# A change to a kernel

A Trainium2 kernel in raw Bass. Each change is traced through the code before it is run; then its result is given, and at the end why.

## The kernel

This version passes the check below. Parts that the changes do not touch are left out, as marked.

~~~python
from contextlib import ExitStack
import concourse.bass as bass
from concourse import mybir
F32 = mybir.dt.float32
F32R = mybir.dt.float32r
ACT = mybir.ActivationFunctionType
ALU = mybir.AluOpType
AX_X = mybir.AxisListType.X
P = 128
SEQS, LEN = 2, 1024
TOKENS = SEQS * LEN
CH = 512
CHUNKS = TOKENS // CH
HALVES = LEN // CH
HEADS, HD = 16, 64
PAIRS = HEADS // 2
STEPS = SEQS * PAIRS
KT = LEN // P
TT = CH // P
EXPERTS = 16
EPAIRS = EXPERTS // 2
# ... lines 22 to 24 left out
MOE_W = {"wg": EPAIRS * P, "wu": EPAIRS * P, "wd": EPAIRS * P, "wc": HALO * P}
# ... lines 26 to 30 left out
SCALE = HD ** -0.5
CW = 128
LO = 32
W_QK = 2 * P
W_V = W_QK + P
# ... lines 36 to 38 left out
    def sb(self, name, shape, dt=F32):
        return self.ctx.enter_context(self.nc.sbuf_tensor(self.tag + name, shape, dt))
    def ps(self, name, shape):
        return self.ctx.enter_context(self.nc.psum_tensor(self.tag + name, shape, F32))
    def sem(self, name):
        return self.ctx.enter_context(self.nc.semaphore(self.tag + name))
class Const:
    pass
def tile(t):
    return slice(t * P, t * P + P)
def first_norm(nc, c, a, x, xn, eps, weights_t, moe_w, sel, head_w, s_in, s_in2, s_head):
    with ExitStack() as ctx:
        at = Place(nc, ctx)
# ... lines 52 to 74 left out
        norm, inverse = ([at.sb(f"{n}{i}", [P, TT]) for i in range(2)] for n in ("norm", "inv"))
# ... lines 76 to 79 left out
        s_fill, s_mean, s_cen, s_sq, s_var, s_sd, s_rs = (
            at.sem(n) for n in ("s_fill", "s_mean", "s_cen", "s_sq", "s_var", "s_sd", "s_rs"))
        s_spread, s_cur, s_logits, s_keep, s_lg, s_whi = (
            at.sem(n) for n in ("s_spread", "s_cur", "s_logits", "s_keep", "s_lg", "s_whi"))
# ... lines 84 to 92 left out
        with nc.Block() as block:
            @block.sync
            def _(sp):
                for i in range(2):
                    sp.dma_start(x[:, i, :], a["x"][:, i * CH:i * CH + CH]).then_inc(s_in, 16)
                sp.dma_start(c.ident[:, :], a["ident"]).then_inc(s_in, 16)
# ... lines 99 to 105 stand in the diff
                    sp.dma_start(t[:, :], a[n]).then_inc(s_raw, 16)
                sp.dma_start(sel_raw[:, :], a["sel"]).then_inc(s_raw, 16)
                for n, t in head_w.items():
                    sp.dma_start(t[:, :], a[n]).then_inc(s_head, 16)
            @block.gpsimd
            def _(pool):
# ... lines 112 to 132 left out
            def _(pe):
                pe.wait_ge(s_fill, 1)
                pe.wait_ge(s_in, 16 * 3)
                for first in (0, 2):
# ... lines 137 to 143 stand in the diff
                    for i in both:
                        pe.wait_ge(s_sq, i + 1)
                        for t in range(TT):
# ... lines 147 to 248 left out
def head_attention(nc, c, a, xn, w, s_head, mlp_w, s_mlp):
    BLK = 128
    BLOCKS = TOKENS // BLK
    GROUPS = 4
    G = 8
    PER_BLOCK = BLK // (GROUPS * G)
    TURNS = BLOCKS * PER_BLOCK
    with ExitStack() as ctx:
        at = Place(nc, ctx, "ha_")
        wq, wkv, wo = (w[n][:, :].rearrange("k (h n) -> k h n", n=P) for n in ("wq0", "wkv0", "wo0"))
# ... lines 259 to 264 left out
        total = [at.sb(f"total{i}", [P, GROUPS]) for i in range(4)]
        rtotal = [at.sb(f"rtotal{i}", [P, GROUPS]) for i in range(4)]
        ex = [at.sb(f"ex{i}", [P, GROUPS, P]) for i in range(4)]
        prob = [at.sb(f"prob{i}", [P, GROUPS, P]) for i in range(4)]
# ... lines 269 to 271 left out
        pj_ps = [at.ps(f"pj_ps{i}", [P, 4, BLK]) for i in range(2)]
        s_ps = [at.ps(f"s_ps{i}", [P, GROUPS, P]) for i in range(2)]
        v_ps, p_ps = at.ps("v_ps", [P, GROUPS, P]), at.ps("p_ps", [P, GROUPS, P])
        o_ps, y_ps = at.ps("o_ps", [P, GROUPS, G * PAIRS]), at.ps("y_ps", [P, BLK])
        s_pj, s_pjout = at.sem("s_pj"), at.sem("s_pjout")
# ... lines 277 to 293 left out
        with nc.Block() as block:
# ... lines 295 to 442 left out
            def _(pool):
                for t in range(TURNS):
                    if t >= 4:
                        pool.wait_ge(s_pturn, t - 3)
                    pool.wait_ge(s_rt, t + 1)
# ... lines 448 to 454 stand in the diff
        g_ps, u_ps, w_ps = ([at.ps(f"{n}{i}", [P, CH]) for i in range(2)] for n in ("g_ps", "u_ps", "w_ps"))
        y_ps, n_ps = at.ps("y_ps", [P, CH]), at.ps("n_ps", [P, CH])
        x_hi, x_lo = ([at.sb(f"xm_{part}{i}", [P, HALO + CH], F32R) for i in range(2)] for part in ("hi", "lo"))
        sg, su = ([at.sb(f"{n}{i}", [P, CH]) for i in range(2)] for n in ("sg", "su"))
        RING = 4
        h = [at.sb(f"h{i}", [P, CH]) for i in range(RING)]
        h_hi, h_lo = ([at.sb(f"h{i}{part}", [P, CH], F32R) for i in range(RING)] for part in ("hi", "lo"))
        own, gate, res, new = (at.sb(n, [P, CH]) for n in ("own", "gate", "res", "new"))
        centred, squares, rsquares = (at.sb(n, [P, CH]) for n in ("n1cen", "n1sq", "r1sq"))
        norm, inverse, rnorm, rclip, rinverse = (at.sb(n, [P, TT]) for n in ("n1norm", "n1inv", "r1norm", "r1clip", "r1inv"))
        s_g, s_u, s_w, s_sg, s_su, s_h, s_hhi, s_hlo, s_y = (
            at.sem(n) for n in ("s_g", "s_u", "s_w", "s_sg", "s_su", "s_h", "s_hhi", "s_hlo", "s_y"))
        s_xhi, s_xlo, s_w8, s_own, s_sum, s_gate, s_gated, s_new = (
# ... lines 468 to 480 stand in the diff
            return n // EPAIRS - 1, NORMS[slice(*NORMS_AT[n % EPAIRS])]
        def hi_lo(w, e):
            return [t[:, tile(e)] for t in moe_w[w]]
# ... lines 484 to 487 left out
        with nc.Block() as block:
            @block.tensor
            def _(pe):
                def product(to, w, e, k, cut, first, last):
                    hi, lo = hi_lo(w, e)
# ... lines 493 to 561 left out
            def _(act):
                act.activation(x_hi[0][:, :], xn[:, 0, :], ACT.Copy).then_inc(s_xhi, 1)
                for n in range(END):
# ... lines 565 to 582 left out
                    for name in names:
# ... lines 584 to 589 left out
                        elif name == "sd":
                            act.wait_ge(s_var, kn + 1)
                            act.activation(norm[:, :], n_ps[:, 0:TT], ACT.Sqrt, bias=eps[:, :]).then_inc(s_sd, 1)
                        elif name == "rsq":
                            act.wait_ge(s_xn, kn + 1)
                            act.activation(rsquares[:, :], xn[:, kn, now], ACT.Square).then_inc(s_rsq, 1)
# ... lines 596 to 601 stand in the diff
                dve.wait_ge(s_xhi, 1)
                dve.tensor_tensor(x_lo[0][:, :], xn[:, 0, :], x_hi[0][:, :].bitcast(F32), ALU.subtract).then_inc(s_xlo, 1)
                for n in range(END):
# ... lines 605 to 615 left out
                    for name in names:
# ... lines 617 to 636 left out
                        elif name == "rclip":
                            dve.wait_ge(s_rsd, kn + 1)
                            dve.tensor_scalar(rclip[:, :], rnorm[:, :], RMS_EPS, None, ALU.max).then_inc(s_rclip, 1)
                        elif name == "rrs":
                            dve.wait_ge(s_rclip, kn + 1)
                            dve.reciprocal(rinverse[:, :], rclip[:, :]).then_inc(s_rrs, 1)
                        elif name == "xr":
                            dve.wait_ge(s_gcol, 1)
# ... lines 645 to 650 stand in the diff
                        dve.wait_ge(s_w8, k + 1)
                        dve.tensor_tensor(own[:, :], xn[:, k, now], w_ps[0][:, :], ALU.mult).then_inc(s_own, 1)
            @block.gpsimd
            def _(pool):
                for n in range(END):
                    k, e = at_chunk(n)
                    t = n - 1
                    if 0 <= t < ALL:
                        r = t % RING
                        if t >= RING:
                            pool.wait_ge(s_y, t - RING + 1)
                        pool.wait_ge(s_hhi, t + 1)
                        pool.tensor_tensor(h_lo[r][:, :], h[r][:, :], h_hi[r][:, :].bitcast(F32), ALU.subtract)\
                            .then_inc(s_hlo, 1)
                    if e == 2 and k + 1 < CHUNKS:
# ... lines 666 to 980 stand in the diff
        w_hi = {n: at.sb(f"{n}_hi", list(t.shape), F32R) for n, t in raw.items()}
        w_lo = {n: at.sb(f"{n}_lo", list(t.shape), F32R) for n, t in raw.items()}
        x_hi, x_lo = (at.sb(n, [P, CH], F32R) for n in ("x_hi", "x_lo"))
        act_hi, act_lo = ([[at.sb(f"act{i}{m}{part}", [P, CH], F32R) for m in range(HT)] for i in range(3)]
                          for part in ("hi", "lo"))
        RING = 3
# ... lines 987 to 989 left out
        BANKS = 7
        bank = [at.ps(f"bank{i}", [P, CH]) for i in range(BANKS + 1)]
        s_hi_w, s_lo_w = at.sem("s_hi_w"), at.sem("s_lo_w")
        s_full = [at.sem(f"s_full{i}") for i in range(BANKS)]
        s_sg, s_t, s_a, s_hi, s_hi_a, s_lo = (at.sem(n) for n in ("s_sg", "s_t", "s_a", "s_hi", "s_hi_a", "s_lo"))
# ... lines 995 to 1000 left out
        def use(k, layer, m, second=0):
# ... lines 1002 to 1012 left out
        with nc.Block() as block:
# ... lines 1014 to 1019 left out
                def bank_free(b, n):
                    if n == 0:
                        return
                    k, layer, m, second = used((n - 1) * BANKS + b)
                    if layer:
                        pe.wait_ge(s_a, k * 2 * HT + (layer - 1) * HT + m + 1)
                    elif second:
                        pe.wait_ge(s_t, k * HT + m + 1)
                    else:
                        pe.wait_ge(s_sg, k * HT + m + 1)
# ... lines 1030 to 1098 left out
            def _(dve):
# ... lines 1100 to 1107 left out
                for k in range(CHUNKS + 1):
# ... lines 1109 to 1139 left out
                    for layer in (1, 2):
                        for m in range(HT):
# ... lines 1142 to 1148 left out
                            hi = act_hi[layer][m]
# ... lines 1150 to 1154 left out
            def _(sp):
                for k in range(CHUNKS):
                    sp.wait_ge(s_fin, k + 1)
                    sp.dma_start(out[:, k * CH:k * CH + CH], fin[:, :]).then_inc(s_store, 16)
                sp.wait_ge(s_store, 16 * CHUNKS)
def two_layers(nc, a, out):
    with ExitStack() as ctx:
# ... lines 1162 to 1168 stand in the diff
        c.cols = at.sb("cols", [P, 2 + 4 * HT + 1 + 1])
# ... lines 1170 to 1175 stand in the diff
        with ExitStack() as first_layer:
            one = Place(nc, first_layer)
            weights_t = one.sb("weights_t", [CW, CHUNKS, CH], F32R)
            moe_w = {n: [one.sb(f"{n}_{part}", [P, size], F32R) for part in ("hi", "lo")] for n, size in MOE_W.items()}
            sel = one.sb("sel", [CW, (EPAIRS + 1) * P], F32R)
            head_w = {n: one.sb("head_" + n, [P, size]) for n, size in HEAD_W.items()}
# ... lines 1182 to 1189 stand in the diff
    import concourse.bacc as bacc
    from concourse.bass_utils import run_bass_kernel_spmd
# ... lines 1192 to 1232 left out
    sel = np.zeros((CW, EPAIRS + 1, P), f)
    for e in range(EXPERTS):
        rows = [e, LO + e] if e < EXPERTS - 1 else [EXPERTS]
# ... lines 1236 to 1256 left out
~~~

## The check

Each version is built for the chip and then run in the instruction-level simulator with its race detector on. The run must end, and the outputs must be finite and agree with the reference within bounds. A version can fail by a data race, a semaphore race, a deadlock, NaN or inf, wrong values, a read of memory that it has not written, or a refusal by the build. The simulator fills memory that was never written with NaN and refuses most reads of bytes that still belong to an earlier tile.

## Change 1, to the kernel above

~~~diff
--- before.py
+++ after.py
@@ -99,7 +99,6 @@
                 for i in range(2, CHUNKS):
                     sp.dma_start(x[:, i, :], a["x"][:, i * CH:i * CH + CH]).then_inc(s_in2, 16)
                 sp.dma_start(c.cols[:, :], a["cols"]).then_inc(s_in2, 16)
-                sp.dma_start(c.diag[:, :], a["diag"]).then_inc(s_in2, 16)
                 sp.dma_start(rw[:, :], a["rw"]).then_inc(s_l, 16)
                 sp.dma_start(rb[:, :, :], a["rb"].rearrange("p (t n) -> p t n", t=TT)).then_inc(s_l, 16)
                 for n, t in raw.items():
@@ -137,7 +136,7 @@
                     both = (first, first + 1)
                     for i in both:
                         if i == 2:
-                            pe.wait_ge(s_in2, 16 * 4)
+                            pe.wait_ge(s_in2, 16 * 3)
                         if i >= 2:
                             pe.wait_ge(s_cur, i - 1)
                         pe.matmul(n_ps[i % 2][:, :], c.mean[:, :], x[:, i, :], start=True, stop=True).then_inc(s_mean, 1)
@@ -448,7 +447,7 @@
                     pool.tensor_tensor(prob[t % 4][:, :, :], ex[t % 4][:, :, :],
                                        rtotal[t % 4][:, :].unsqueeze(2).to_broadcast([P, GROUPS, P]), ALU.mult)\
                         .then_inc(s_norm, 1)
-def moe_ffn(nc, c, x, xn, xr, eps, weights_t, moe_w, sel):
+def moe_ffn(nc, c, x, xn, xr, xr_hi, xr_lo, eps, weights_t, moe_w, sel):
     with ExitStack() as ctx:
         at = Place(nc, ctx)
         gcol = at.sb("gcol", [P, 1])
@@ -468,13 +467,13 @@
             at.sem(n) for n in ("s_xhi", "s_xlo", "s_w8", "s_own", "s_sum", "s_gate", "s_gated", "s_new"))
         s_mean, s_cen, s_sq, s_var, s_sd, s_rs, s_spread, s_xn = (
             at.sem(n) for n in ("s_mean", "s_cen", "s_sq", "s_var", "s_sd", "s_rs", "s_spread", "s_xn"))
-        s_rsq, s_rvar, s_rsd, s_rclip, s_rrs, s_rspread, s_xr = (
-            at.sem(n) for n in ("s_rsq", "s_rvar", "s_rsd", "s_rclip", "s_rrs", "s_rspread", "s_xr"))
+        s_rsq, s_rvar, s_rsd, s_rclip, s_rrs, s_rspread, s_xr, s_xrhi, s_xrlo = (
+            at.sem(n) for n in ("s_rsq", "s_rvar", "s_rsd", "s_rclip", "s_rrs", "s_rspread", "s_xr", "s_xrhi", "s_xrlo"))
         s_gcol = at.sem("s_gcol")
         ALL = CHUNKS * EPAIRS
         NORMS = ("sum", "gate", "gated", "new", "mean", "cen", "sq", "var", "sd", "rs", "spread", "xn",
-                 "rsq", "rvar", "rsd", "rclip", "rrs", "rspread", "xr")
-        NORMS_AT = ((), (0, 2), (2, 4), (4, 7), (7, 10), (10, 13), (13, 16), (16, 19))
+                 "rsq", "rvar", "rsd", "rclip", "rrs", "rspread", "xr", "xr_hi", "xr_lo")
+        NORMS_AT = ((), (0, 2), (2, 4), (4, 7), (7, 10), (10, 13), (13, 16), (16, 21))
         def norms(n):
             if n < EPAIRS or n % EPAIRS == 0:
                 return 0, ()
@@ -596,6 +595,9 @@
                         elif name == "rsd":
                             act.wait_ge(s_rvar, kn + 1)
                             act.activation(rnorm[:, :], n_ps[:, 0:TT], ACT.Sqrt).then_inc(s_rsd, 1)
+                        elif name == "xr_hi":
+                            act.wait_ge(s_xr, kn + 1)
+                            act.activation(xr_hi[:, kn, :], xr[:, kn, :], ACT.Copy).then_inc(s_xrhi, 1)
             @block.vector
             def _(dve):
                 dve.tensor_scalar(gcol[:, :], c.cols[:, 1:2], 1.0, float(P) ** 0.5, ALU.add, ALU.mult).then_inc(s_gcol, 1)
@@ -645,6 +647,10 @@
                             dve.wait_ge(s_rspread, kn + 1)
                             dve.scalar_tensor_tensor(out=xr[:, kn, :], in0=xn[:, kn, now], scalar=gcol[:, :], in1=n_ps[:, :],
                                                      op0=ALU.mult, op1=ALU.mult).then_inc(s_xr, 1)
+                        elif name == "xr_lo":
+                            dve.wait_ge(s_xrhi, kn + 1)
+                            dve.tensor_tensor(xr_lo[:, kn, :], xr[:, kn, :], xr_hi[:, kn, :].bitcast(F32), ALU.subtract)\
+                               .then_inc(s_xrlo, 1)
                     if n < ALL and e == EPAIRS - 1:
                         if k:
                             dve.wait_ge(s_sum, k)
@@ -666,315 +672,335 @@
                         pool.wait_ge(s_xhi, k + 2)
                         pool.tensor_tensor(x_lo[(k + 1) % 2][:, :], xn[:, k + 1, :], x_hi[(k + 1) % 2][:, :].bitcast(F32),
                                            ALU.subtract).then_inc(s_xlo, 1)
-def attention(nc, c, a, xr):
+def attention(nc, c, a, xr, xr_hi, xr_lo):
     with ExitStack() as ctx:
         at = Place(nc, ctx)
-        w_cur = at.sb("w_cur", [P, 2, W_V])
-        wo_cur = at.sb("wo_cur", [P, 2, P])
-        q_a, k_a, q_b, k_b = (at.sb(n, [P, 2, 2, LEN], F32R) for n in ("q_a", "k_a", "q_b", "k_b"))
-        own_rows = [slice(0, HD), slice(HD, P)]
-        other_rows = [slice(HD, P), slice(0, HD)]
+        w_raw = at.sb("w_raw", [P, PAIRS, W_V])
+        w_hi, w_lo = (at.sb(n, [P, PAIRS, W_QK], F32R) for n in ("w_hi", "w_lo"))
+        wo = at.sb("wo", [P, PAIRS, P])
+        diag = at.sb("diag_all", [P, LEN])
+        q_hi, q_lo, k_hi, k_lo = (at.sb(n, [P, 2, LEN], F32R) for n in ("q_hi", "q_lo", "k_hi", "k_lo"))
+        q_max = at.sb("q_max", [P, LEN], F32R)
+        minus = at.sb("minus", [P, P], F32R)
         v_cur = at.sb("v_cur", [P, 2, KT, P])
-        RING = 8
-        prob = at.sb("prob", [P, RING, CH])
+        RING = 6
+        prob = at.sb("prob", [P, RING, 2, CH])
         acc = at.sb("acc", [P, HALVES, 2, CH])
         mx_part = at.sb("mx_part", [P, 2, KT, 2])
-        mx_row = at.sb("mx_row", [P, 2, KT])
-        rden = at.sb("rden", [P, HALVES, CH])
-        o_n = at.sb("o_n", [P, HALVES, CH])
-        st_ps, mx_ps, o_ps, pj_ps = (at.ps(n, [P, 2, CH]) for n in ("st_ps", "mx_ps", "o_ps", "pj_ps"))
-        s_qfill, s_kfill = at.sem("s_qfill"), at.sem("s_kfill")
-        s_w, s_wo = ([at.sem(f"{n}{i}") for i in range(2)] for n in ("s_w", "s_wo"))
-        s_pj = [at.sem(f"s_pj{i}") for i in range(2)]
-        s_st, s_exp, s_mx, s_mxr = (at.sem(n) for n in ("s_st", "s_exp", "s_mx", "s_mxr"))
-        s_pv, s_acc = at.sem("s_pv"), at.sem("s_acc")
-        s_hi, s_lo, s_v, s_row = (at.sem(n) for n in ("s_hi", "s_lo", "s_v", "s_row"))
-        s_den, s_rcp, s_on, s_out = (at.sem(n) for n in ("s_den", "s_rcp", "s_on", "s_out"))
+        mx_row = at.sb("mx_row", [P, 2, HD])
+        o_sum, rden, o_n = (at.sb(n, [P, HALVES, CH]) for n in ("o_sum", "rden", "o_n"))
+        st_ps = at.ps("st_ps", [P, 2, 2, CH])
+        mx_ps = at.ps("mx_ps", [P, 2, CH])
+        o_ps, pj_ps = at.ps("o_ps", [P, CH]), at.ps("pj_ps", [P, CH])
+        s_fill, s_rowfill, s_w, s_wo, s_whi, s_wlo = (
+            at.sem(n) for n in ("s_fill", "s_rowfill", "s_w", "s_wo", "s_whi", "s_wlo"))
+        s_pj = at.sem("s_pj")
+        s_st, s_exp, s_acc, s_pv = (at.sem(n) for n in ("s_st", "s_exp", "s_acc", "s_pv"))
+        s_mx, s_mxr, s_row, s_max = (at.sem(n) for n in ("s_mx", "s_mxr", "s_row", "s_max"))
+        s_hi, s_lo, s_v, s_den, s_osum, s_rcp, s_on, s_out = (
+            at.sem(n) for n in ("s_hi", "s_lo", "s_v", "s_den", "s_osum", "s_rcp", "s_on", "s_out"))
+        BATCHES = 8
+        ADDS = 14
+        RCPS = 4
         QK = (("qk", 0, 0), ("qk", 1, 0), ("qk", 1, 1), ("qk", 0, 1))
-        RCPS = 4
-        ADDS = 28
-        slots = [[] for _ in range(48)]
-        for place, u in zip((0, 4, 7, 11), QK):
-            slots[place].append(u)
-        for half, place in ((0, 27), (1, 3)):
-            slots[place].append(("den", half))
-            for n in range(RCPS):
-                slots[place + 1 + 2 * n].append(("rcp", half, n))
-            slots[place + 9].append(("norm", half))
-            slots[place + 12].append(("out", half))
-        for half, place in enumerate((17, 19)):
-            slots[place].append(("v", half))
-        for n, place in enumerate([i for i in range(9, 48) if i not in (30, 34, 35)][:32]):
-            slots[place].append(("mx", n))
-        for h, place in enumerate((36, 46)):
-            slots[place].append(("tr", h))
-        mx_tiles = [(h, i, 0) for h in range(2) for i in range(TT)]
-        mx_tiles += [(h, i, 1) for h in range(2) for i in range(TT)]
-        mx_tiles += [(h, i, keys) for h in range(2) for i in range(TT, KT) for keys in range(2)]
-        def stands(u, m):
-            if u[0] in ("qk", "v", "tr", "mx"):
-                return -1 <= m < STEPS - 1
-            return 0 <= m - u[1] < STEPS
-        turns = [(u, m) for m in range(-1, STEPS + 1) for slot in slots for u in slot
-                 if u[0] in ("qk", "v", "tr", "den", "out") and stands(u, m)]
+        BEFORE = (QK[0], QK[1], QK[2], ("tr", 1), ("out", 1), QK[3], ("v", 0), ("tr", 0))
+        AFTER = {1: ("den", 1), 2: ("out", 0), 5: ("den", 0), 6: ("v", 1)}
+        AHEAD = {**{u: 1 for u in QK}, ("v", 0): 1, ("v", 1): 1, ("tr", 0): 1, ("tr", 1): 0, ("den", 0): 0,
+                 ("den", 1): -1, ("out", 0): -1, ("out", 1): -1}
+        MX = [(i, keys) for first in (0, TT) for keys in range(2) for i in range(first, first + TT)]
+        def before(m, b):
+            q = m + AHEAD[BEFORE[b]]
+            return (q, BEFORE[b]) if 0 <= q < STEPS else None
+        def after(m, b):
+            if b not in AFTER:
+                return None
+            q = m + AHEAD[AFTER[b]]
+            return (q, AFTER[b]) if 0 <= q < STEPS else None
+        turns = [u for m in range(-1, STEPS + 1) for b in range(BATCHES) for u in (before(m, b), after(m, b)) if u]
         turn_of = {turn: n for n, turn in enumerate(turns)}
-        def bank(u, m):
-            n = turn_of[u, m]
-            return n % 2, n // 2
-        def here(slot, m):
-            return [u for u in slots[slot] if stands(u, m)]
+        def maximum(m, b, second):
+            n = 2 * (BATCHES * (m + 1) + b - 3) + second
+            return (n // 16, n % 16) if 0 <= n < 16 * STEPS else None
         def half_of(half):
             return slice(half * CH, half * CH + CH)
+        def rows(h):
+            return slice(HD * h, HD * h + HD)
+        def chunk(q, half):
+            return q // PAIRS * HALVES + half
         with nc.Block() as block:
             @block.sync
             def _(sp):
-                def load(p):
-                    if p >= 2:
-                        i, n = bank(("v", 1), p - 3)
-                        sp.wait_ge(s_pj[i], n + 1)
-                    sp.dma_start(w_cur[:, p % 2, :], a["w1"][p % PAIRS, :, :]).then_inc(s_w[p % 2], 16)
-                    if p >= 2:
-                        i, n = bank(("out", 1), p - 1)
-                        sp.wait_ge(s_pj[i], n + 1)
-                    sp.dma_start(wo_cur[:, p % 2, :], a["wo1"][p % PAIRS, :, :]).then_inc(s_wo[p % 2], 16)
-                for p in range(STEPS):
-                    load(p)
+                for p in range(PAIRS):
+                    sp.dma_start(w_raw[:, p, :], a["w1"][p, :, :]).then_inc(s_w, 16)
+                sp.wait_ge(s_fill, 1)
+                sp.dma_start(diag[0:KT, :], a["diag"]).then_inc(s_wo, 16)
+                sp.dma_start(diag[HD:HD + KT, :], a["diag"]).then_inc(s_wo, 16)
+                for p in range(PAIRS):
+                    sp.dma_start(wo[:, p, :], a["wo1"][p, :, :]).then_inc(s_wo, 16)
             @block.tensor
             def _(pe):
-                def pv(m, s):
-                    half, j = s // KT, s % KT
-                    pe.wait_ge(s_exp, 32 * m + 2 * s + 2)
-                    if j == 0 and m >= 1:
-                        pe.wait_ge(s_on, 2 * (m - 1) + half + 1)
-                    for h in range(2):
-                        mm = pe.matmul(o_ps[64 * h:64 * h + 64, half, :], v_cur[:, m % 2, j, HD * h:HD * h + HD],
-                                       prob[:, (2 * s + h) % RING, :], start=(j == 0), stop=(j == KT - 1),
-                                       skip_group_check=True)
-                    mm.then_inc(s_pv, 1)
-                def bank_free(u, m):
-                    n = turn_of[u, m] - 2
-                    if n < 0:
+                def bank_free(turn):
+                    if turn == 0:
                         return
-                    old, m_old = turns[n]
-                    if old[0] == "qk":
-                        pe.wait_ge(s_lo, 10 * (m_old + 1) + 2 * QK.index(old) + 2)
-                    elif old[0] == "tr":
-                        pe.wait_ge(s_lo, 10 * (m_old + 1) + 9 + old[1])
-                    elif old[0] == "v":
-                        pe.wait_ge(s_v, 2 * (m_old + 1) + old[1] + 1)
-                    elif old[0] == "den":
-                        pe.wait_ge(s_den, 2 * (m_old - old[1]) + old[1] + 1)
+                    q, u = turns[turn - 1]
+                    if u[0] == "qk":
+                        pe.wait_ge(s_lo, 4 * q + QK.index(u) + 1)
+                    elif u[0] == "tr":
+                        pe.wait_ge(s_max, 2 * q + u[1] + 1)
+                    elif u[0] == "v":
+                        pe.wait_ge(s_v, 2 * q + u[1] + 1)
+                    elif u[0] == "den":
+                        pe.wait_ge(s_den, 2 * q + u[1] + 1)
                     else:
-                        pe.wait_ge(s_out, 2 * (m_old - old[1]) + old[1] + 1)
-                def unit(u, m):
-                    nxt = (m + 1) % 2
-                    i, n = bank(u, m)
-                    bank_free(u, m)
-                    out = pj_ps[:, i, :]
+                        pe.wait_ge(s_out, 2 * q + u[1] + 1)
+                def unit(q, u):
+                    bank_free(turn_of[q, u])
+                    p = q % PAIRS
                     if u[0] == "qk":
                         _, t, half = u
-                        if u == QK[0]:
-                            pe.wait_ge(s_w[nxt], 16 * ((m + 1) // 2 + 1))
-                        mm = pe.matmul(out, w_cur[:, nxt, tile(t)], xr[:, (m + 1) // PAIRS * HALVES + half, :],
-                                       start=True, stop=True)
+                        if u == QK[0] and q < PAIRS:
+                            pe.wait_ge(s_wlo, q + 1)
+                        hi, lo = xr_hi[:, chunk(q, half), :], xr_lo[:, chunk(q, half), :]
+                        pe.matmul(pj_ps[:, :], w_hi[:, p, tile(t)], hi, start=True, stop=False)
+                        pe.matmul(pj_ps[:, :], w_hi[:, p, tile(t)], lo, start=False, stop=False)
+                        mm = pe.matmul(pj_ps[:, :], w_lo[:, p, tile(t)], hi, start=False, stop=True)
                     elif u[0] == "v":
-                        for i_v in range(TT):
-                            mm = pe.matmul(out[:, tile(i_v)], xr[:, (m + 1) // PAIRS * HALVES + u[1], tile(i_v)],
-                                           w_cur[:, nxt, W_QK:W_V], start=True, stop=True)
+                        for i in range(TT):
+                            mm = pe.matmul(pj_ps[:, tile(i)], xr[:, chunk(q, u[1]), tile(i)], w_raw[:, p, W_QK:W_V],
+                                           start=True, stop=True)
                     elif u[0] == "tr":
-                        pe.wait_ge(s_row, 2 * (m + 1) + u[1] + 1)
-                        mm = pe.transpose(out[0:KT, 0:P], mx_row[:, u[1], :], c.ident[:, :])
+                        pe.wait_ge(s_row, 2 * q + u[1] + 1)
+                        mm = pe.transpose(pj_ps[:, 0:P], mx_row[:, :, :].rearrange("p h i -> p (h i)"), c.ident[:, :])
                     elif u[0] == "den":
-                        q, half = m - u[1], u[1]
-                        pe.wait_ge(s_acc, ADDS * q + 14 * (half + 1))
+                        half = u[1]
+                        pe.wait_ge(s_acc, ADDS * q + 7 * (half + 1))
                         for h in range(2):
-                            mm = pe.matmul(out[64 * h:64 * h + 64, :], c.ones[:, 0:64], acc[:, half, h, :],
+                            mm = pe.matmul(pj_ps[rows(h), :], c.ones[:, 0:HD], acc[:, half, h, :],
                                            start=True, stop=True, skip_group_check=True)
                     else:
-                        q, half = m - u[1], u[1]
-                        pe.wait_ge(s_wo[q % 2], 16 * (q // 2 + 1))
+                        half = u[1]
+                        if q == 0 and half == 0:
+                            pe.wait_ge(s_wo, 16 * (2 + PAIRS))
                         pe.wait_ge(s_on, 2 * q + half + 1)
-                        mm = pe.matmul(out, wo_cur[:, q % 2, :], o_n[:, half, :], start=True, stop=True)
-                    mm.then_inc(s_pj[i], 1)
-                def maxima(n, m):
-                    h, i, keys = mx_tiles[n]
-                    nxt = (m + 1) % 2
-                    if n in (0, 8, 16):
-                        pe.wait_ge(s_lo, 10 * (m + 1) + {0: 4, 8: 6, 16: 8}[n])
-                    if n >= 2 or m >= 0:
-                        pe.wait_ge(s_mxr, 32 * (m + 1) + n - 1)
-                    pe.matmul(mx_ps[:, n % 2, :], q_a[:, nxt, h, tile(i)], k_a[:, nxt, h, half_of(keys)],
-                              start=True, stop=True).then_inc(s_mx, 1)
-                def beside(slot, m):
-                    for u in here(slot, m):
-                        if u[0] == "mx":
-                            maxima(u[1], m)
-                        elif u[0] not in ("rcp", "norm"):
-                            unit(u, m)
+                        mm = pe.matmul(pj_ps[:, :], wo[:, p, :], o_n[:, half, :], start=True, stop=True)
+                    mm.then_inc(s_pj, 1)
+                def maxima(q, n):
+                    i, keys = MX[n]
+                    if n in (0, 4, 8):
+                        pe.wait_ge(s_lo, 4 * q + {0: 2, 4: 3, 8: 4}[n])
+                    if n or q:
+                        pe.wait_ge(s_mxr, 16 * q + n)
+                    for h in range(2):
+                        mm = pe.matmul(mx_ps[:, h, :], q_hi[rows(h), q % 2, tile(i)], k_hi[rows(h), q % 2, half_of(keys)],
+                                       start=True, stop=True)
+                    mm.then_inc(s_mx, 1)
+                def scores(m, s):
+                    half, j = s // KT, s % KT
+                    if j == 0:
+                        pe.wait_ge(s_max, 2 * m + half + 1)
+                    if m or s >= 2:
+                        pe.wait_ge(s_exp, 16 * m + s - 1)
+                    st = st_ps[:, s % 2, :, :]
+                    for h in range(2):
+                        pe.matmul(st[:, h, :], k_hi[rows(h), m % 2, tile(j)], q_hi[rows(h), m % 2, half_of(half)],
+                                  start=True, stop=False)
+                    for h in range(2):
+                        pe.matmul(st[:, h, :], k_hi[rows(h), m % 2, tile(j)], q_lo[rows(h), m % 2, half_of(half)],
+                                  start=False, stop=False)
+                    for h in range(2):
+                        pe.matmul(st[:, h, :], k_lo[rows(h), m % 2, tile(j)], q_hi[rows(h), m % 2, half_of(half)],
+                                  start=False, stop=False)
+                    for h in range(2):
+                        mm = pe.matmul(st[:, h, :], minus[rows(h), :], q_max[rows(h), half_of(half)],
+                                       start=False, stop=True)
+                    mm.then_inc(s_st, 1)
+                def outputs(m, s):
+                    half, j = s // KT, s % KT
+                    if s == 0:
+                        pe.wait_ge(s_v, 2 * m + 2)
+                    if j == 0 and (m or half):
+                        pe.wait_ge(s_osum, 2 * m + half)
+                    pe.wait_ge(s_exp, 16 * m + s + 1)
+                    for h in range(2):
+                        mm = pe.matmul(o_ps[rows(h), :], v_cur[:, m % 2, j, rows(h)], prob[:, (16 * m + s) % RING, h, :],
+                                       start=(j == 0), stop=(j == KT - 1), skip_group_check=True)
+                    mm.then_inc(s_pv, 1)
                 for m in range(-1, STEPS + 1):
-                    own = 0 <= m < STEPS
-                    for s in range(16):
-                        half, j = s // KT, s % KT
-                        if own and s == 0:
-                            if m == 0:
-                                pe.wait_ge(s_kfill, 3)
-                            pe.wait_ge(s_v, 2 * m + 2)
-                        for h in range(2):
-                            if own:
-                                if s == 0:
-                                    pe.wait_ge(s_lo, 10 * m + 9 + h)
-                                if m or s or h:
-                                    pe.wait_ge(s_exp, 32 * m + 2 * s + h - 1)
-                                pe.matmul(st_ps[:, h, :], k_a[:, m % 2, h, tile(j)], q_a[:, m % 2, h, half_of(half)],
-                                          start=True, stop=False)
-                                pe.matmul(st_ps[:, h, :], k_b[:, m % 2, h, tile(j)], q_b[:, m % 2, h, half_of(half)],
-                                          start=False, stop=True).then_inc(s_st, 1)
-                            beside(3 * s + h, m)
-                        if s == 0 and m >= 1:
-                            pv(m - 1, 15)
-                        if s and own:
-                            pv(m, s - 1)
-                        beside(3 * s + 2, m)
+                    for b in range(BATCHES):
+                        first, second = maximum(m, b, 0), maximum(m, b, 1)
+                        if first:
+                            maxima(*first)
+                        if 0 <= m < STEPS:
+                            if m == 0 and b == 0:
+                                pe.wait_ge(s_fill, 2)
+                            scores(m, 2 * b)
+                            scores(m, 2 * b + 1)
+                        if second:
+                            maxima(*second)
+                        if before(m, b):
+                            unit(*before(m, b))
+                        last = 16 * m + 2 * b - 2
+                        if 0 <= last < 16 * STEPS:
+                            outputs(last // 16, last % 16)
+                            outputs(last // 16, last % 16 + 1)
+                        if after(m, b):
+                            unit(*after(m, b))
             @block.scalar
             def _(act):
+                def split(p):
+                    act.wait_ge(s_w, 16 * PAIRS)
+                    act.activation(w_hi[:, p, :], w_raw[:, p, 0:W_QK], ACT.Copy).then_inc(s_whi, 1)
+                def unit(q, u):
+                    if u[0] == "qk":
+                        _, t, half = u
+                        if u == QK[0] and q >= 2:
+                            act.wait_ge(s_st, 16 * (q - 1))
+                        act.wait_ge(s_pj, turn_of[q, u] + 1)
+                        act.activation((k_hi if t else q_hi)[:, q % 2, half_of(half)], pj_ps[:, :], ACT.Copy)\
+                           .then_inc(s_hi, 1)
+                    elif u[0] == "v":
+                        if u[1] == 0 and q >= 2:
+                            act.wait_ge(s_pv, 16 * (q - 1))
+                        act.wait_ge(s_pj, turn_of[q, u] + 1)
+                        act.activation(v_cur[:, q % 2, TT * u[1]:TT * u[1] + TT, :],
+                                       pj_ps[:, :].rearrange("p (t n) -> p t n", t=TT), ACT.Copy).then_inc(s_v, 1)
+                    elif u[0] == "den":
+                        half = u[1]
+                        if q:
+                            act.wait_ge(s_on, 2 * (q - 1) + half + 1)
+                        act.wait_ge(s_pj, turn_of[q, u] + 1)
+                        act.activation(rden[:, half, :], pj_ps[:, :], ACT.Copy).then_inc(s_den, 1)
+                def keep(q, half):
+                    if q:
+                        act.wait_ge(s_on, 2 * (q - 1) + half + 1)
+                    act.wait_ge(s_pv, 16 * q + KT * (half + 1))
+                    act.activation(o_sum[:, half, :], o_ps[:, :], ACT.Copy).then_inc(s_osum, 1)
+                split(0)
                 for m in range(-1, STEPS + 1):
-                    nxt = (m + 1) % 2
-                    for slot in range(48):
-                        s, h = slot // 3, slot % 3
-                        if 0 <= m < STEPS and h < 2:
-                            act.wait_ge(s_st, 32 * m + 2 * s + h + 1)
-                            if m or s >= 4:
-                                act.wait_ge(s_pv, 16 * m + s - 3)
-                                p = 16 * m + s - 4
-                                act.wait_ge(s_acc, ADDS * (p // 16) + 14 * (p % 16 // KT) + 2 * max(1, p % KT))
-                            act.activation(prob[:, (2 * s + h) % RING, :], st_ps[:, h, :], ACT.Exp, scale=SCALE)\
-                               .then_inc(s_exp, 1)
-                        for u in here(slot, m):
-                            if u[0] == "qk":
-                                _, t, half = u
-                                i, n = bank(u, m)
-                                if u == QK[0] and m >= 1:
-                                    act.wait_ge(s_st, 32 * m)
-                                act.wait_ge(s_pj[i], n + 1)
-                                cut = half_of(half)
-                                to = q_a if t == 0 else k_a
-                                for head in range(2):
-                                    rows = own_rows[head]
-                                    second = q_b[rows, nxt, head, cut] if t == 0 else k_a[other_rows[head], nxt, head, cut]
-                                    act.activation(to[rows, nxt, head, cut], pj_ps[rows, i, :], ACT.Copy)
-                                    act.activation(second, pj_ps[rows, i, :], ACT.Copy).then_inc(s_hi, 1)
-                            elif u[0] == "den":
-                                q, half = m - u[1], u[1]
-                                i, n = bank(u, m)
-                                if q:
-                                    act.wait_ge(s_on, 2 * (q - 1) + half + 1)
-                                act.wait_ge(s_pj[i], n + 1)
-                                act.activation(rden[:, half, :], pj_ps[:, i, :], ACT.Copy).then_inc(s_den, 1)
-                            elif u[0] == "v":
-                                i, n = bank(u, m)
-                                if u[1] == 0 and m >= 1:
-                                    act.wait_ge(s_pv, 16 * m)
-                                act.wait_ge(s_pj[i], n + 1)
-                                act.activation(v_cur[:, nxt, TT * u[1]:TT * u[1] + TT, :],
-                                               pj_ps[:, i, :].rearrange("p (t n) -> p t n", t=TT), ACT.Copy)\
-                                   .then_inc(s_v, 1)
+                    for b in range(BATCHES):
+                        if 0 <= m < STEPS:
+                            for s in (2 * b, 2 * b + 1):
+                                n = 16 * m + s
+                                act.wait_ge(s_st, n + 1)
+                                if n >= RING:
+                                    old = n - RING
+                                    act.wait_ge(s_pv, old + 1)
+                                    act.wait_ge(s_acc, ADDS * (old // 16) + 7 * (old % 16 // KT) + max(1, old % KT))
+                                act.activation(prob[:, n % RING, :, :], st_ps[:, s % 2, :, :], ACT.Exp, scale=SCALE)\
+                                   .then_inc(s_exp, 1)
+                        if before(m, b):
+                            unit(*before(m, b))
+                        if m == -1 and b < PAIRS - 1:
+                            split(b + 1)
+                        if b == 4 and 0 <= m < STEPS:
+                            keep(m, 0)
+                        if b == 0 and m >= 1:
+                            keep(m - 1, 1)
+                        if after(m, b):
+                            unit(*after(m, b))
             @block.vector
             def _(dve):
-                dve.memset(c.y[:, :], 0.0)
-                for h in range(2):
-                    d = dve.memset(q_b[other_rows[h], :, h, :].bitcast(F32), 0.0)
-                d.then_inc(s_qfill, 1)
+                def split(p):
+                    dve.wait_ge(s_whi, p + 1)
+                    dve.tensor_tensor(w_lo[:, p, :], w_raw[:, p, 0:W_QK], w_hi[:, p, :].bitcast(F32), ALU.subtract)\
+                       .then_inc(s_wlo, 1)
+                def low(q, u):
+                    _, t, half = u
+                    dve.wait_ge(s_hi, 4 * q + QK.index(u) + 1)
+                    hi, lo = (k_hi, k_lo) if t else (q_hi, q_lo)
+                    dve.tensor_tensor(lo[:, q % 2, half_of(half)], pj_ps[:, :], hi[:, q % 2, half_of(half)].bitcast(F32),
+                                      ALU.subtract).then_inc(s_lo, 1)
+                def spread_max(q, u):
+                    half = u[1]
+                    dve.wait_ge(s_pj, turn_of[q, u] + 1)
+                    dve.tensor_tensor(q_max[:, half_of(half)].rearrange("p (i n) -> p i n", i=TT),
+                                      pj_ps[:, 0:P].unsqueeze(1).to_broadcast([P, TT, P]),
+                                      diag[:, half_of(half)].rearrange("p (i n) -> p i n", i=TT), ALU.mult)\
+                       .then_inc(s_max, 1)
+                def add_out(q, u):
+                    half = u[1]
+                    if q % PAIRS:
+                        dve.wait_ge(s_out, 2 * (q - 1) + half + 1)
+                    dve.wait_ge(s_pj, turn_of[q, u] + 1)
+                    y = c.y[:, q // PAIRS * LEN + half * CH:q // PAIRS * LEN + half * CH + CH]
+                    if q % PAIRS:
+                        dve.tensor_tensor(y, pj_ps[:, :], y, ALU.add).then_inc(s_out, 1)
+                    else:
+                        dve.tensor_copy(y, pj_ps[:, :]).then_inc(s_out, 1)
+                def maxima(q, n):
+                    i, keys = MX[n]
+                    dve.wait_ge(s_mx, 16 * q + n + 1)
+                    dve.reduce_max(mx_part[:, :, i, keys:keys + 1], mx_ps[:, :, :], AX_X).then_inc(s_mxr, 1)
+                    if n in (7, 15):
+                        first = 0 if n == 7 else TT
+                        dve.wait_ge(s_mxr, 16 * q + n + 1)
+                        dve.reduce_max(mx_row[:, :, first:first + TT], mx_part[:, :, first:first + TT, :], AX_X)\
+                           .then_inc(s_row, 1)
+                def invert(q, half, first):
+                    if first == 0:
+                        dve.wait_ge(s_den, 2 * q + half + 1)
+                    for n in (first, first + 1):
+                        part = rden[:, half, tile(n)]
+                        dve.reciprocal(part, part).then_inc(s_rcp, 1)
+                def normalize(q, half):
+                    if q:
+                        dve.wait_ge(s_pj, turn_of[q - 1, ("out", half)] + 1)
+                    dve.wait_ge(s_osum, 2 * q + half + 1)
+                    dve.wait_ge(s_rcp, RCPS * (2 * q + half + 1))
+                    dve.tensor_tensor(o_n[:, half, :], o_sum[:, half, :], rden[:, half, :], ALU.mult).then_inc(s_on, 1)
+                dve.memset(mx_row[:, :, :], 0.0).then_inc(s_rowfill, 1)
+                dve.memset(mx_part[:, :, :, :], 0.0).then_inc(s_rowfill, 1)
+                split(0)
                 for m in range(-1, STEPS + 1):
-                    nxt = (m + 1) % 2
-                    for slot in range(48):
-                        for u in here(slot, m):
-                            if u[0] == "qk":
-                                _, t, half = u
-                                i, n = bank(u, m)
-                                cut = half_of(half)
-                                for h in range(2):
-                                    rows = own_rows[h]
-                                    dve.wait_ge(s_hi, 8 * (m + 1) + 2 * QK.index(u) + h + 1)
-                                    hi = (q_a if t == 0 else k_a)[rows, nxt, h, cut]
-                                    to = q_a[other_rows[h], nxt, h, cut] if t == 0 else k_b[rows, nxt, h, cut]
-                                    dve.tensor_tensor(to, pj_ps[rows, i, :], hi.bitcast(F32), ALU.subtract)\
-                                       .then_inc(s_lo, 1)
-                            elif u[0] == "tr":
-                                h = u[1]
-                                i, n = bank(u, m)
-                                if m == -1 and h == 0:
-                                    dve.wait_ge(s_qfill, 1)
-                                dve.wait_ge(s_pj[i], n + 1)
-                                first = other_rows[h].start
-                                dve.tensor_tensor(
-                                    q_b[first:first + KT, nxt, h, :].rearrange("p (i n) -> p i n", i=KT),
-                                    pj_ps[0:KT, i, 0:P].unsqueeze(1).to_broadcast([KT, KT, P]),
-                                    c.diag[:, :].rearrange("p (i n) -> p i n", i=KT), ALU.mult).then_inc(s_lo, 1)
-                            elif u[0] == "rcp":
-                                _, half, n = u
-                                q = m - half
-                                dve.wait_ge(s_den, 2 * q + half + 1)
-                                part = rden[:, half, tile(n)]
-                                dve.reciprocal(part, part).then_inc(s_rcp, 1)
-                            elif u[0] == "norm":
-                                half = u[1]
-                                q = m - half
-                                if q:
-                                    i, n = bank(("out", half), m - 1)
-                                    dve.wait_ge(s_pj[i], n + 1)
-                                dve.wait_ge(s_pv, 16 * q + KT * (half + 1))
-                                dve.wait_ge(s_rcp, RCPS * (2 * q + half + 1))
-                                dve.tensor_tensor(o_n[:, half, :], o_ps[:, half, :], rden[:, half, :], ALU.mult)\
-                                   .then_inc(s_on, 1)
-                            elif u[0] == "out":
-                                half = u[1]
-                                q = m - half
-                                i, n = bank(u, m)
-                                if q:
-                                    dve.wait_ge(s_out, 2 * (q - 1) + half + 1)
-                                dve.wait_ge(s_pj[i], n + 1)
-                                y = c.y[:, q // PAIRS * LEN + half * CH:q // PAIRS * LEN + half * CH + CH]
-                                dve.tensor_tensor(y, pj_ps[:, i, :], y, ALU.add).then_inc(s_out, 1)
-                            elif u[0] == "mx":
-                                n = u[1]
-                                h, i, keys = mx_tiles[n]
-                                if (i, keys) == (0, 0) and m >= 0:
-                                    dve.wait_ge(s_row, 2 * m + h + 1)
-                                dve.wait_ge(s_mx, 32 * (m + 1) + n + 1)
-                                dve.reduce_max(mx_part[:, h, i, keys:keys + 1], mx_ps[:, n % 2, :], AX_X)\
-                                   .then_inc(s_mxr, 1)
-                                if (i, keys) == (KT - 1, 1):
-                                    if m >= 0:
-                                        i_tr, n_tr = bank(("tr", h), m - 1)
-                                        dve.wait_ge(s_pj[i_tr], n_tr + 1)
-                                    dve.wait_ge(s_mxr, 32 * (m + 1) + n + 1)
-                                    dve.reduce_max(mx_row[:, h, :], mx_part[:, h, :, :], AX_X).then_inc(s_row, 1)
+                    for b in range(BATCHES):
+                        first, second = maximum(m, b, 0), maximum(m, b, 1)
+                        if first:
+                            if first == (0, 0):
+                                dve.wait_ge(s_rowfill, 2)
+                            maxima(*first)
+                        last_b = b - 1
+                        if last_b >= 0 and after(m, last_b) and AFTER[last_b][0] == "out":
+                            add_out(*after(m, last_b))
+                        at_b = before(m, b)
+                        if at_b and at_b[1][0] == "tr":
+                            if at_b == (0, ("tr", 0)):
+                                dve.wait_ge(s_wo, 16 * (2 + PAIRS))
+                            spread_max(*at_b)
+                        if second:
+                            maxima(*second)
+                        if at_b and at_b[1][0] == "qk":
+                            low(*at_b)
+                        if at_b and at_b[1][0] == "out":
+                            add_out(*at_b)
+                        if m == -1 and b < PAIRS - 1:
+                            split(b + 1)
+                        if b in (6, 7) and 0 <= m < STEPS:
+                            invert(m, 0, 2 * (b - 6))
+                        if b in (2, 3) and m >= 1:
+                            invert(m - 1, 1, 2 * (b - 2))
+                        if b == 7 and 0 <= m < STEPS:
+                            normalize(m, 0)
+                        if b == 3 and m >= 1:
+                            normalize(m - 1, 1)
             @block.gpsimd
             def _(pool):
-                for h in range(2):
-                    pool.memset(k_b[other_rows[h], :, h, :].bitcast(F32), 0.0).then_inc(s_kfill, 1)
-                pool.wait_ge(s_kfill, 2)
-                for h in range(2):
-                    first = other_rows[h].start
-                    d = pool.memset(k_b[first:first + KT, :, h, :].bitcast(F32), -1.0)
-                d.then_inc(s_kfill, 1)
+                pool.memset(diag[:, :], 0.0).then_inc(s_fill, 1)
+                pool.memset(minus[:, :].bitcast(F32), -1.0).then_inc(s_fill, 1)
                 for m in range(STEPS):
                     for s in range(16):
                         half, j = s // KT, s % KT
                         if j == 0:
                             continue
-                        for h in range(2):
-                            new, total = prob[:, (2 * s + h) % RING, :], acc[:, half, h, :]
-                            if j == 1:
-                                first = prob[:, (2 * s + h - 2) % RING, :]
-                                if m:
-                                    i, n = bank(("den", half), m - 1 + half)
-                                    pool.wait_ge(s_pj[i], n + 1)
-                            else:
-                                first = total
-                                pool.wait_ge(s_acc, ADDS * m + 14 * half + 2 * (j - 1) + h - 1)
-                            pool.wait_ge(s_exp, 32 * m + 2 * s + h + 1)
-                            pool.tensor_tensor(total, first, new, ALU.add).then_inc(s_acc, 1)
+                        new, total = prob[:, (16 * m + s) % RING, :, :], acc[:, half, :, :]
+                        if j == 1:
+                            old = prob[:, (16 * m + s - 1) % RING, :, :]
+                            if m:
+                                pool.wait_ge(s_pj, turn_of[m - 1, ("den", half)] + 1)
+                        else:
+                            old = total
+                            pool.wait_ge(s_acc, ADDS * m + 7 * half + j - 1)
+                        pool.wait_ge(s_exp, 16 * m + s + 1)
+                        pool.tensor_tensor(total, old, new, ALU.add).then_inc(s_acc, 1)
 def mlp_ffn(nc, c, x, xn, out, raw, s_mlp):
     with ExitStack() as ctx:
         at = Place(nc, ctx)
@@ -1162,7 +1188,6 @@
         at = Place(nc, ctx)
         c = Const()
         c.ident = at.sb("ident", [P, P])
-        c.diag = at.sb("diag", [KT, LEN])
         c.ones = at.sb("ones", [P, P])
         c.mean = at.sb("mean", [P, P])
         c.y = at.sb("y", [P, TOKENS])
@@ -1170,6 +1195,7 @@
         x = at.sb("x", [P, CHUNKS, CH])
         xn = at.sb("xn", [P, CHUNKS, HALO + CH])
         xr = at.sb("xr", [P, CHUNKS, CH])
+        xr_hi, xr_lo = (at.sb(n, [P, CHUNKS, CH], F32R) for n in ("xr_hi", "xr_lo"))
         eps = at.sb("eps", [P, 1])
         mlp_w = {n: at.sb(f"{n}_w", [P, of, size]) for n, (of, size) in MLP_W.items()}
         s_in, s_in2, s_mlp = at.sem("s_in"), at.sem("s_in2"), at.sem("s_mlp")
@@ -1182,8 +1208,8 @@
             s_head = one.sem("s_head")
             first_norm(nc, c, a, x, xn, eps, weights_t, moe_w, sel, head_w, s_in, s_in2, s_head)
             head_attention(nc, c, a, xn, head_w, s_head, mlp_w, s_mlp)
-            moe_ffn(nc, c, x, xn, xr, eps, weights_t, moe_w, sel)
-        attention(nc, c, a, xr)
+            moe_ffn(nc, c, x, xn, xr, xr_hi, xr_lo, eps, weights_t, moe_w, sel)
+        attention(nc, c, a, xr, xr_hi, xr_lo)
         mlp_ffn(nc, c, x, xn, out, mlp_w, s_mlp)
 def kernel(**inputs):
     import numpy as np
~~~

### Trace

1. Hunks, in order.
 - `first_norm`: drops the `c.diag` DMA; `s_in2` wait goes 16*4 to 16*3.
 - `moe_ffn`: new `xr_hi`, `xr_lo`, `s_xrhi`, `s_xrlo`; `NORMS` grows to 21 names, last cut (16, 21); ACT "xr_hi", DVE "xr_lo".
 - `attention`: rewritten. All pair weights resident, their q/k part split hi/lo; `pj_ps` one bank, `st_ps` four, `mx_ps` two, `o_ps` one; `prob` ring of 6; batches `BEFORE`/`AFTER`; `c.y` memset gone.
 - `two_layers`: `c.diag` removed, `xr_hi`/`xr_lo` added, calls updated.

2. `s_in2`: two x chunks plus cols is 3 DMAs, 48, and the PE wait is 48. Other waits on `s_in2` in left-out lines cannot be seen. `c.diag` has no printed reader left.

3. `NORMS`: index 16 is "rrs", 17 "rspread", 18 "xr", 19 "xr_hi", 20 "xr_lo"; slice(16, 21) takes all five. ACT waits `s_xr` kn+1, DVE waits `s_xrhi` kn+1 after its own "xr". No circle between these: ACT's copy needs only DVE's earlier instruction. Attention reads them in a later Block.

4. Space. PSUM: 4 + 2 + 1 + 1 = 8 banks. SBUF in attention per partition: w_raw 12288, w_hi/w_lo 16384, wo 4096, diag 4096, q/k 32768, q_max 4096, minus 512, v_cur 8192, prob 24576, acc 8192, mx 640, three outputs 12288: 128128 bytes. Printed shared tensors add about 51 KB. About 179 KB stands against 208 KiB usable, before `mlp_w`, whose sizes are left out. Other phases grow by 12288 bytes net; their totals cannot be formed.

5. Does the single `pj_ps` bank get reused safely? `turns` lists before then after per (m, b), the order PE issues. `bank_free` waits on the reader of turn-1: qk by `s_lo` 4q+index+1, which implies ACT's copy since `low` waits `s_hi`; tr by `s_max`; v by `s_v`; den by `s_den`; out by `s_out`. Counts: tr0 of q runs at (q-1, 7), tr1 at (q, 3), so `s_max` is 2q+1 then 2q+2. den0 at (q, 5), den1 at (q+1, 1); out0 at (q+1, 2), out1 at (q+1, 4). All monotone.

6. First trips. ACT `split(0)` waits 128 on `s_w`, the total of 8 loads. DVE `split(0)` follows `s_whi` 1; PE qk0 waits `s_wlo` 1. ACT unit, then `split(1)`; DVE `low`, then `split(1)`. No circle. PE's v reads `w_raw` behind the same chain.

7. Maxima. m=-1, b=3 gives n=0; (0, 2) second gives n=15; (15, 2) second gives 255, the last. n=0 waits `s_lo` 4q+2 (q half 0, k half 0), n=4 waits 4q+3 (k half 1), n=8 waits 4q+4 (q half 1). `mx_ps` reuse waits `s_mxr` 16q+n. DVE does `spread_max` before the second maximum while PE issues the second maximum first: deadlock? The transpose needs `s_row` from an earlier batch (n=7 at b=6, n=15 at b=2), not the second reduction, so PE reaches it and DVE proceeds. At b=3 the turn before tr1 is out0, added by DVE at b=3 ahead of `spread_max`.

8. Subtraction of the maximum. `mx_row` is zeroed, [P, 2, 64]; its transpose puts head h, tile i on partition 64h+i. `diag` is zeroed by Pool, then rows 0:8 and 64:72 loaded after `s_fill` 1, and DVE waits `s_wo` 160 = 16*10 before the first use. Unused rows multiply to zero, and stale entries are finite because both `mx` buffers were cleared. Contracting with -1 in `minus[rows(h), :]` gives minus the row's own maximum. PE waits `s_fill` 2 before `minus`. `mx_row` rewrites at n=7 (q, b6) follow DVE's wait for tr1 at b3; n=15 rewrites follow tr0's wait.

9. `q_max` rewrites: tr0 for q+1 is issued at (q, 7) after scores 14 and 15 of q. Matmuls complete in program order by the Trainium skill's TensorE page, so `s_pj` proves those reads over. tr1 likewise comes after the earlier step's half 1.

10. Scores: two row tiles (partitions 0 and 64) write different banks `st[:, 0]` and `st[:, 1]`, avoiding the row-tile collision the Trainium skill's PSUM page describes. Reuse waits `s_exp` 16m+s-1, the exp of s-2. The low parts were waited for at maxima n=8. The q/k slot for q>=2 waits `s_st` 16(q-1), the last score of q-2, whose maxima are earlier on PE.

11. `prob`: exp n waits `s_pv` n-5 and the add that read slot n-6; for j=0, max(1, 0) names the j=1 add. Seven adds per half, 14 per step, match `ADDS`. Exp 2b needs outputs 2b-6, issued in batch b-2. `acc` reuse waits `s_pj` of the previous den; Pool's chain waits `s_acc` 14m+7half+j-1.

12. `o_ps`: outputs of s=8 run at b=5 and wait `s_osum` 2m+1; `keep(m, 0)` at ACT b=4 waits `s_pv` 16m+8, reached by PE batch 4. Before those outputs PE runs out1, waiting `s_on` from `normalize(m-1, 1)` at b=3, whose inputs are `keep` at b=0 and den1 at b=1. Half 1: `keep(m-1, 1)` at b=0 waits outputs 14, 15, issued in that batch. At m=16 the final outputs, den1, out0 and out1 all run.

13. `rden`: four reciprocals per half, `s_rcp` 4(2q+half+1). `o_n` rewrites wait the earlier out turn. `v_cur` slots wait `s_pv` 16(q-1).

14. `c.y` without the memset: `q % PAIRS == 0` copies, so steps 0 and 8 write both sequences' columns first; later adds wait `s_out`.

15. Legality: matmul operands share start partitions; DVE takes one PSUM input each time; F32R tiles are written through F32R outputs or bitcast memsets of -1, exact. `reduce_max` writes [P, 2, 1] from [P, 2, 512]; the element count fits, though a shape check of the builder is unseen. Values: hi·hi + hi·lo + lo·hi keeps the scores at least as fine as before, and the rounded maximum cancels between numerator and denominator.

16. No fault was found. The riskiest new access is the lone `pj_ps` bank; `bank_free` with `turns[turn - 1]` closes it. Hidden SBUF sizes and the keep-one reduce shape are the remaining risks. The forecast is that it passes.

Verdict before the run: it passes the check (chance of passing: 77 in 100).

### Result

The version passed the check. It also gave the right result on a Trainium2 chip.

## Why change 1 passed

A near version deadlocked:

~~~text
DeadlockException: Deadlock detected!
simulate(): machine quiescent with 19 timeline(s) still parked — deadlock:
  core 0 I-11135: parked on SemWait { wait: SyncWait { sync_type: semaphore, id: 183, ant_name: Some("s_st"), wait_mode: sem_ge_imm, wait_value: Some(1), wait_reg: None }, receive_overhead_ns: 8 }
  core 0 I-12593: parked on SemWait { wait: SyncWait { sync_type: semaphore, id: 176, ant_name: Some("s_fill"), wait_mode: sem_ge_imm, wait_value: Some(2), wait_reg: None }, receive_overhead_ns: 11 }
[cut]
~~~

From that version to this one:

~~~diff
--- before.py
+++ after.py
@@ -733,4 +733,5 @@
                 for p in range(PAIRS):
                     sp.dma_start(w_raw[:, p, :], a["w1"][p, :, :]).then_inc(s_w, 16)
+                sp.wait_ge(s_fill, 1)
                 sp.dma_start(diag[0:KT, :], a["diag"]).then_inc(s_wo, 16)
                 sp.dma_start(diag[HD:HD + KT, :], a["diag"]).then_inc(s_wo, 16)
@@ -832,5 +833,5 @@
                         if 0 <= m < STEPS:
                             if m == 0 and b == 0:
-                                pe.wait_ge(s_fill, 1)
+                                pe.wait_ge(s_fill, 2)
                             scores(m, 2 * b)
                             scores(m, 2 * b + 1)
@@ -964,5 +965,4 @@
                         if at_b and at_b[1][0] == "tr":
                             if at_b == (0, ("tr", 0)):
-                                dve.wait_ge(s_fill, 2)
                                 dve.wait_ge(s_wo, 16 * (2 + PAIRS))
                             spread_max(*at_b)
@@ -985,4 +985,5 @@
             @block.gpsimd
             def _(pool):
+                pool.memset(diag[:, :], 0.0).then_inc(s_fill, 1)
                 pool.memset(minus[:, :].bitcast(F32), -1.0).then_inc(s_fill, 1)
                 for m in range(STEPS):
~~~

The place that could most easily have broken is the diagonal's start-up count. Code rule: a `wait_ge` needs increments that some instruction posts, and `diag` must be cleared before the two row loads land in it.

Here Pool posts two: `pool.memset(diag[:, :], 0.0).then_inc(s_fill, 1)` and then the `minus` memset. SP's `sp.wait_ge(s_fill, 1)` holds the loads behind the clear. `minus` cannot supply that first increment: by the GPSIMD page each core takes Pool instructions in turn and one completes only when all eight cores are done. PE's `pe.wait_ge(s_fill, 2)` covers `minus`, and DVE's `s_wo` wait for 16 * 10 = 160 is met only after the clear.

The near version lacked the `diag` memset, so `minus` gave the only printed increment, while DVE had `dve.wait_ge(s_fill, 2)`. The message shows I-12593 parked on `s_fill` at 2. Behind it DVE never reduces maximum 9, so by the code PE stops at `maxima(0, 10)`, which waits for `s_mxr` at 10, ahead of the first `scores`; that would also wait for the missing `s_max`, so `scores` never starts; I-11135, parked on `s_st` at 1, is likely ACT's first exp wait. With the DVE wait alone dropped, `diag`'s other rows would never have been written; not run.

The trace in hindsight. The forecast was right. Step 8 decided it: clear, `s_fill` 1, loads, then `s_wo` 160, with PE waiting for `s_fill` 2.

Step 7's "At b=3 the turn before tr1 is out0" fails at m=0: `after(0, 2)` is None because q is -1, so the turn before is `("qk", 1, 1)` for q=1. DVE ran its `low` at b=2, so the argument still closes.

Step 16 ranked the lone `pj_ps` bank as riskiest; the near version broke at the fill count instead. Step 15's claim that scores stay as fine looked at the score products; the q/k projection also went from one matmul on unsplit operands to three split ones.

Steps 2 and 4 rested on left-out lines. The pass settles the hidden SBUF total and the `reduce_max` shape.

To carry over. When a rewrite adds a scratch buffer that is cleared and then partly loaded, count the increments posted to its fill semaphore against every wait on it, and check that the load itself waits for the clear.
